# A change to a kernel

A Trainium2 kernel in raw Bass. Each change is traced through the code before it is run; then its result is given, and at the end why.

## The inputs

From the reference program:

~~~python
kernel_name = 'mk_decoder_preln_d4_seqx_r8_b63dd3'
~~~

The reference program's inputs, by name, type and shape:

~~~text
x: float32 [8, 128, 128]
ctx_1024: float32 [8, 128, 128]
mask_Bx1xSxS2_ik1: int32 [8, 1, 128, 128]
L0_attn_Wi: float32 [128, 128]
L0_attn_Wf: float32 [128, 128]
L0_attn_Wg: float32 [128, 128]
L0_attn_Wo: float32 [128, 128]
L0_attn_ni: float32 [128]
L0_attn_nf: float32 [128]
L0_attn_ng: float32 [128]
L0_attn_no: float32 [128]
L0_attn_nout: float32 [128]
L0_xattn_Wq: float32 [128, 128]
L0_xattn_Wk: float32 [128, 128]
L0_xattn_Wv: float32 [128, 128]
L0_xattn_Wo: float32 [128, 128]
L0_xattn_q_norm_w: float32 [8]
L0_xattn_k_norm_w: float32 [8]
L0_ffn_Wg: float32 [128, 8]
L0_ffn_bg: float32 [8]
L0_ffn_We: float32 [8, 128, 128]
L0_ffn_be: float32 [8, 128]
L1_attn_WQ: float32 [128, 128]
L1_attn_WK: float32 [128, 128]
L1_attn_WV: float32 [128, 128]
L1_attn_WO: float32 [128, 128]
L1_xattn_Wq: float32 [128, 128]
L1_xattn_bq: float32 [128]
L1_xattn_Wkv: float32 [128, 256]
L1_xattn_bkv: float32 [256]
L1_xattn_Wo: float32 [128, 128]
L1_xattn_bo: float32 [128]
L1_ffn_Wg: float32 [128, 6]
L1_ffn_bg: float32 [6]
L1_ffn_W1: float32 [6, 128, 256]
L1_ffn_b1: float32 [6, 256]
L1_ffn_W2: float32 [6, 256, 128]
L1_ffn_b2: float32 [6, 128]
L2_attn_Wq: float32 [128, 128]
L2_attn_Wk: float32 [128, 128]
L2_attn_Wv: float32 [128, 128]
L2_attn_Wo: float32 [128, 128]
L2_attn_omega: float32 [128, 64]
L2_attn_W1: float32 [128, 512]
L2_attn_b1: float32 [512]
L2_attn_W2: float32 [512, 128]
L2_attn_b2: float32 [128]
L2_attn_gamma: float32 [128]
L2_attn_beta: float32 [128]
L2_xattn_Wq: float32 [128, 128]
L2_xattn_bq: float32 [128]
L2_xattn_Wk: float32 [128, 128]
L2_xattn_bk: float32 [128]
L2_xattn_Wv: float32 [128, 128]
L2_xattn_bv: float32 [128]
L2_xattn_Wo: float32 [128, 128]
L2_xattn_bo: float32 [128]
L2_ffn_gate_w: float32 [16, 128]
L2_ffn_w_gate: float32 [16, 128, 64]
L2_ffn_w_up: float32 [16, 128, 64]
L2_ffn_w_down: float32 [16, 64, 128]
L2_ffn_sw_gate: float32 [128, 64]
L2_ffn_sw_up: float32 [128, 64]
L2_ffn_sw_down: float32 [64, 128]
L3_attn_W_KQV: float32 [384, 128]
L3_attn_W_O: float32 [128, 128]
L3_xattn_Wk: float32 [128, 128]
L3_xattn_Wv: float32 [128, 128]
L3_xattn_bv: float32 [128]
L3_xattn_Wq: float32 [128, 128]
L3_xattn_bq: float32 [128]
L3_xattn_Wo: float32 [128, 128]
L3_xattn_bo: float32 [128]
L3_ffn_routing_token: float32 [128]
L3_ffn_light_gamma: float32 [128]
L3_ffn_light_w1: float32 [128, 64]
L3_ffn_light_b1: float32 [64]
L3_ffn_light_w2: float32 [64, 128]
L3_ffn_light_b2: float32 [128]
L3_ffn_heavy_gamma: float32 [128]
L3_ffn_heavy_w1: float32 [128, 512]
L3_ffn_heavy_b1: float32 [512]
L3_ffn_heavy_w2: float32 [512, 128]
L3_ffn_heavy_b2: float32 [128]
~~~

## The kernel

This version passes the check below. Parts that the changes do not touch are left out, as marked.

~~~python
from contextlib import ExitStack
import numpy as np
import concourse.bass as bass
from concourse import mybir
F32 = mybir.dt.float32
BF16 = mybir.dt.bfloat16
I32 = mybir.dt.int32
ALU = mybir.AluOpType
ACT = mybir.ActivationFunctionType
AX = mybir.AxisListType
P = 128
B = 8
GB = 4
GROUPS = B // GB
W4 = GB * P
H = 16
HD = P // H
HG = 4
VW = 32
E0, E1, E2, K2 = 8, 6, 16, 8
HID1 = 256
HE2 = 64
MH, MD = 2, 64
MAGIC = 12582912.0
NEG = -1.0e30
LAYERS = ["pre", "L0a", "L0x", "L0f", "L1a", "L1x", "L1f", "L2a", "L2x", "L2f", "L3a", "L3x", "L3f"]
DESCENT = 50
ROUND = 6
PICKED = float(min(128 * 9 // 8, P))
STAGES = len(LAYERS) - 1
# ... lines 31 to 47 left out
ROWS = [("ni", P), ("nf", P), ("ng", P), ("nout", P), ("no", P), ("qn", HD), ("kn", HD), ("bg0", E0), ("bg1", E1),
        ("L1x_bv", P), ("L1x_bo", P), ("L2a_b2", P), ("L2x_bv", P), ("L2x_bo", P), ("L3x_bv", P), ("L3x_bo", P),
        ("L3f_lb2", P), ("L3f_hb2", P), ("L3f_rt", P)]
COLS = [("L1x_bq", 1), ("L1x_bk", 1), ("L2x_bq", 1), ("L2x_bk", 1), ("L3x_bq", 1), ("L1f_b1", 2 * E1),
        ("L2a_b1", 4), ("gamma", 1), ("beta", 1), ("L3f_lg", 1), ("L3f_lb1", 1), ("L3f_hg", 1), ("L3f_hb1", 4)]
CONSTS = [("ident", P), ("heads", HG), ("c0", HD), ("s0", HD), ("c3", HD), ("s3", HD), ("keepT", P), ("tri", E0 * E0), ("ident3", E2)]
BCONSTS = [("identb", P), ("causalb", P), ("alibi0", H * P), ("alibi1", H // 2 * P), ("alibi2", H // 2 * P)]
def offsets(plan):
    at, out = 0, {}
    for name, n in plan:
        out[name] = (at, n)
        at += n
    return out, at
WPLAN = weight_plan()
WOFF, NW = offsets([x for v in WPLAN.values() for x in v])
ROFF, NR = offsets(ROWS)
COFF, NC = offsets(COLS)
KOFF, NK = offsets(CONSTS)
BOFF, NB = offsets(BCONSTS)
def weave(*programs):
    at = [next(p, None) for p in programs]
    while any(a is not None for a in at):
        i = min((a, i) for i, a in enumerate(at) if a is not None)[1]
        at[i] = next(programs[i], None)
def build(nc, x_d, ctx_d, mask_d, w_d, r_d, c_d, k_d, b_d, out_d, marks):
    stack = ExitStack()
    known = dict(marks)
    def sb(name, shape, dt=F32):
        return stack.enter_context(nc.sbuf_tensor(name, shape, dt))
# ... lines 77 to 103 left out
            def own(name, shape, dt=F32):
                return sb(f"{name}{g}", shape, dt)
# ... lines 106 to 143 left out
    ps = stack.enter_context(nc.psum_tensor("ps", [P, 8 * 512], F32))
    def banks_of(g):
        def bank(i, n=1):
            return ps[:, (4 * g + i) * 512:(4 * g + i + n) * 512]
        return bank
    all_banks = ps[:, :].rearrange("p (b c) -> p b c", c=512)
    def pair(g, half):
        return all_banks[:, 4 * g + 2 * half:4 * g + 2 * half + 2, :]
    def heads_of(pr2):
        return pr2.rearrange("p i (j k) -> p i j k", j=HG)
    def w(name, rows=P):
        at, n = WOFF[name]
        return wt[0:rows, at:at + n]
    def row(name, rows=P):
        at, n = ROFF[name]
        return rowt[0:rows, at:at + n]
    def col(name, i=0, rows=P):
        return colt[0:rows, COFF[name][0] + i:COFF[name][0] + i + 1]
    def const(name):
        at, n = KOFF[name]
        return kt[:, at:at + n]
    def four(t):
        return t.rearrange("p (b d) -> p b d", b=GB)
    ident = const("ident")
    def bconst(name):
        at, n = BOFF[name]
        return bt[:, at:at + n]
# ... lines 171 to 173 left out
    loaded = {n: stack.enter_context(nc.semaphore(f"loaded_{n}"))
              for n in list(WPLAN) + ["rows", "consts", "alibi", "x0", "x1", "ctx0", "ctx1", "mask0", "mask1"]}
    stored = stack.enter_context(nc.semaphore("stored"))
    descent = stack.enter_context(nc.semaphore("descent_step"))
    semaphores = {f"pre_{e}": stack.enter_context(nc.semaphore(f"pre_{e}")) for e in ("tensor", "vector", "gpsimd")}
    semaphores |= {f"{l}_{e}{g}": stack.enter_context(nc.semaphore(f"{l}_{e}{g}"))
                   for l in LAYERS[1:] for e in ("tensor", "vector", "scalar", "gpsimd") for g in range(GROUPS)}
    class Steps:
        def __init__(self, who, group=None):
            self.who, self.group, self.count = who, group, {}
        def begin(self, layer):
            self.layer = layer
            self.sem = f"{layer}_{self.who}" + ("" if self.group is None else str(self.group))
        def step(self, name=None):
            n = self.count[self.sem] = self.count.get(self.sem, 0) + 1
            if name is not None:
                marks[self.group, f"{self.layer}.{name}"] = (self.sem, n)
            return semaphores[self.sem], 1
        def at(self, name, group=None):
            g = None if name.startswith("pre.") else self.group if group is None else group
            sem, n = known.get((g, name), ("pre_vector", 1))
            return semaphores[sem], n
        def last(self, back=0):
            return semaphores[self.sem], self.count[self.sem] - back
    def beat(turn, k=0):
        return 30 + 10 * turn + k
    SCALES = {l: float(P if l == "L2x" else HD) ** -0.5 for l in ("L0x", "L1a", "L1x", "L2x", "L3a")}
    UNITS = 2 * GB
    HH = H // 2
    LEAD = 3
    LAST_BIAS = {"L1x": "L1x_bo", "L2a": "L2a_b2", "L2x": "L2x_bo", "L3x": "L3x_bo", "L3f": "L3f_lb2"}
    def keys_of(t, b):
        return t.KT[:, b * P:(b + 1) * P].unsqueeze(1).to_broadcast([P, HG, P])
    def own_head():
        return const("heads").unsqueeze(2).to_broadcast([P, HG, P])
    block = stack.enter_context(nc.Block())
    @block.sync
    def _(sp):
        def load_weights(l):
            at = WOFF[WPLAN[l][0][0]][0]
            n = sum(c for _, c in WPLAN[l])
            sp.dma_start(wt[:, at:at + n], w_d[:, at:at + n]).then_inc(loaded[l], 16)
        sp.dma_start(tiles[0].x[:, :, :], x_d[0:GB, :, :].rearrange("b p d -> p b d")).then_inc(loaded["x0"], 16)
        sp.dma_start(tiles[1].x[:, :, :], x_d[GB:B, :, :].rearrange("b p d -> p b d")).then_inc(loaded["x1"], 16)
        sp.dma_start(rowt[:, :], r_d.to_broadcast([P, NR])).then_inc(loaded["rows"], 16)
# ... lines 219 to 232 left out
        for g in range(GROUPS):
            sp.wait_ge(*s[g].at(f"{LAYERS[STAGES]}.x"))
            sp.dma_start(out_d[g * GB:(g + 1) * GB, :, :].rearrange("b p d -> p b d"), tiles[g].x[:, :, :]).then_inc(stored, 16)
        sp.wait_ge(stored, 16 * GROUPS)
    @block.gpsimd
    def _(pool):
        p = Steps("gpsimd")
        p.begin("pre")
        pool.memset(negh[:, :], -0.5).then_inc(*p.step("negh"))
        pool.memset(ones[:, :], 1.0).then_inc(*p.step("ones"))
        pool.memset(magic[:, 0:1], MAGIC).then_inc(*p.step())
        pool.memset(magic[:, 1:2], -MAGIC).then_inc(*p.step())
        pool.memset(tiny[:, :], 1e-10).then_inc(*p.step())
        for t in tiles:
            pool.memset(t.vaug[:, :, :, :], 1.0).then_inc(*p.step("vaug"))
            pool.memset(t.vv[:, :, :, :], 1.0).then_inc(*p.step("vv"))
        pool.memset(rt_k[:, :], 1.0 / PICKED).then_inc(*p.step("rt_k"))
        pool.wait_ge(*p.last())
        def program(g):
            s, t = Steps("gpsimd", g), tiles[g]
            def rsqrt(out, src, name):
                pool.wait_ge(*s.at(f"{s.layer}.{name}"))
                pool.tensor_tensor(out, src, negh[:, :], ALU.pow).then_inc(*s.step(name + "_r"))
            def spread_keys(n, l):
                first = 0 if l in ("L1x", "L2x") else 1
                for b in range(first, GB):
                    yield n, ((1 + b if first == 0 else 19) if b < 2 else beat(2 * (b - 2) + g))
                    if b == first:
                        pool.wait_ge(*s.at(f"{l}.KT"))
                        if l == "L0x":
                            for other in range(GROUPS):
                                pool.wait_ge(*s.at("L0x.qrot", other))
                        if first == 0:
                            for other in range(GROUPS):
                                pool.wait_ge(*s.at(f"{l}.xn", other))
                    if b >= 2:
                        pool.wait_ge(*s.at(f"{l}.S{b - 2}"))
                    pool.tensor_tensor(t.KTm[:, b % 2, :, :], keys_of(t, b), own_head(), ALU.mult).then_inc(*s.step(f"keys{b}"))
                    if b == 1:
                        yield from add_bias(n, 19, l)
            def add_bias(n, phase, l):
                if l in LAST_BIAS:
                    yield n, phase
                    pool.wait_ge(*s.at(f"{l}.xn"))
                    pool.tensor_tensor(t.x[:, :, :], t.x[:, :, :], row(LAST_BIAS[l]).unsqueeze(1).to_broadcast([P, GB, P]), ALU.add)\
                        .then_inc(*s.step("xb"))
            for n, l in enumerate(LAYERS[1:STAGES + 1]):
                s.begin(l)
                yield n, 0
                rsqrt(t.rs[:, :], t.ve[:, :], "var")
                if l == "L0a":
                    for k, name in ((2, "ms"), (11, "ms1"), (12, "ms2")):
                        yield n, k
                        rsqrt(t.s4b[:, 0:GB], t.s4[:, 0:GB], name)
                        if g == GROUPS - 1 and k == 2:
                            yield n, 6
                            pool.wait_ge(*p.at("pre.gss"))
                            pool.tensor_tensor(gsc[:, 1:2], gsc[:, 0:1], negh[0:E2, 0:1], ALU.pow).then_inc(*p.step("gss_r"))
                if l in ("L2a", "L3x"):
                    yield from add_bias(n, 4, l)
# ... lines 293 to 297 left out
                if l == "L0f":
                    for e in range(2, E0, 2):
                        yield n, 22 + 4 * e
                        pool.wait_ge(*s.at(f"L0f.x{e}.{GB - 1}"))
                        if e > 2:
                            pool.wait_ge(*s.last())
                        pool.tensor_tensor(t.hid[:, 0, :], t.hid[:, 0, :], t.hid[:, e // 2, :], ALU.add).then_inc(*s.step(f"sum{e}"))
                if l in ("L2f", "L3f"):
                    yield n, 2
# ... lines 307 to 310 left out
    def _(pe):
        def mm(out, lhsT, rhs, start=True, stop=True, **k):
            return pe.matmul(out, lhsT, rhs, start=start, stop=stop, **k)
# ... lines 314 to 316 left out
        def program(g):
            s, t, bank = Steps("tensor", g), tiles[g], banks_of(g)
            x, xn, xnT, ctxT, QT, KT, pr, PT, hid = t.x, t.xn, t.xnT, t.ctxT, t.QT, t.KT, t.pr, t.PT, t.hid
            def seq(bk, b):
                return bank(bk)[:, b * P:(b + 1) * P]
            def turn_rows(bk, src, name):
                for b in range(GB):
                    ins = pe.transpose(seq(bk, b), src[:, b, :], ident)
                ins.then_inc(*s.step(name))
            def project_rows(bk, srcT, weight, name):
                for b in range(GB):
                    ins = mm(seq(bk, b), srcT[:, b * P:(b + 1) * P], weight)
                ins.then_inc(*s.step(name))
            def project_cols(bk, srcT, weight, name):
                mm(bank(bk), weight, srcT[:, :]).then_inc(*s.step(name))
            def attend(n, l):
                def masked(b, r):
                    out = bank(r)
                    if l == "L1x":
                        odd = out.rearrange("p (j k) -> p j k", j=HG)[:, 1::2, :]
                        mm(out, identb, alibi0[:, HG * r:HG * r + HG, :], stop=False)
                        mm(odd, identb, alibi1[:, 2 * r:2 * r + 2, :], start=False, stop=False)
                        mm(odd, identb, alibi2[:, 2 * r:2 * r + 2, :], start=False, stop=False)
                    else:
                        mask = t.dmask[:, b, :] if l == "L2x" else causalb
                        mm(out, identb, mask.unsqueeze(1).to_broadcast([P, HG, P]), stop=False)
                def scores(b):
                    pe.wait_ge(*s.at(f"{l}.keys{b}"))
                    for i in range(GB):
                        r = 32 * i
                        ins = mm(bank(i), QT[r:r + 32, b * P:(b + 1) * P], t.KTm[r:r + 32, b % 2, :, :], start=False, tile_position=(r, 0))
                    ins.then_inc(*s.step(f"S{b}"))
                def turned(u):
                    pe.wait_ge(*s.at(f"{l}.sub{u}"))
                    for j in range(HH):
                        ins = pe.transpose(heads_of(pair(g, u % 2))[:, j // HG, j % HG, :], pr[:, (u % 2) * HH + j, :], ident)
                    ins.then_inc(*s.step(f"T{u}"))
                def weighted(u):
                    b, half = divmod(u, 2)
                    pe.wait_ge(*s.at(f"{l}.exp{u}"))
                    for j in range(HH):
                        at = 32 * (j % HG)
                        ins = mm(bank(2 * half)[at:at + 32, j // HG * P:(j // HG + 1) * P], t.vaug[:, b, HH * half + j, :], PT[:, half * HH + j, :],
                                 tile_position=(0, at))
                    ins.then_inc(*s.step(f"O{u}"))
                def back(b):
                    for i in range(GB):
                        ins = pe.transpose(seq((b + 1) % GB, i), t.ot[b][:, i * P:(i + 1) * P], ident)
                    ins.then_inc(*s.step(f"OR{b}"))
# ... lines 366 to 408 left out
            def out_proj(n, l, weight):
                yield n, (beat(2 * GB - 1, 8) if g == 0 else 130)
                pe.wait_ge(*s.at(f"{l}.co{GB - 1}"))
                turn_rows(3 * g, t.co, "coTp")
                yield n, (beat(2 * GB + 1, 1) if g == 0 else 131)
                pe.wait_ge(*s.at(f"{l}.coT"))
                project_rows(3 - 3 * g, t.coT, weight, "y")
            def gates(bk, weight, n):
                for b in range(GB):
                    ins = mm(bank(bk)[:, b * n:(b + 1) * n], xnT[:, b * P:(b + 1) * P], weight)
                ins.then_inc(*s.step("lg"))
            def turn_keys():
                pe.wait_ge(*s.at("L0a.x"))
                pe.wait_ge(*s.at("L0x.krot"))
                turn_rows(1, t.td, "KTp")
            def turn_gates(n, l, k):
                yield n, 12
                pe.wait_ge(*s.at(f"{l}.gw"))
                for b in range(GB):
                    ins = pe.transpose(bank(3)[0:k, b * P:(b + 1) * P], t.gw[:, b, 0:k], ident)
                ins.then_inc(*s.step("gwTp"))
            def gate_bias(n, l, k, bias, phase):
                yield n, phase
                pe.wait_ge(*s.at(f"{l}.gwT"))
                for b in range(GB):
                    ins = mm(seq(3, b), t.gwTT[0:k, b * P:(b + 1) * P], bias)
                ins.then_inc(*s.step("gb"))
            for n, l in enumerate(LAYERS[1:STAGES + 1]):
                s.begin(l)
                if l != "L0a":
                    yield n, 0
                    if g == 0:
                        pe.wait_ge(loaded[l], 16)
                if l in ("L0x", "L1x", "L2x", "L3x"):
                    if l == "L0x":
                        pe.wait_ge(*s.at("L0a.kraw"))
                    else:
                        project_cols(1, ctxT, w(f"{l}_wk"), "k")
                    project_rows(2, ctxT, w(f"{l}_wv"), "v")
                if l == "L2a" and g == 0:
                    yield n, 0.5
                    pe.wait_ge(loaded["L2a"], 16)
                    for m in range(2):
                        for h in range(MH):
                            r = slice(MD * h, MD * h + MD)
                            ins = mm(seq(h, m), w(f"L2a_w{'qk'[m]}")[r, :], w("L2a_om")[r, :], tile_position=(MD * h, 0))
                    ins.then_inc(*s.step("zwp"))
                if l not in ("L0a", "L3f"):
                    yield n, 2
                    pe.wait_ge(*s.at(f"{l}.xn"))
                    turn_rows(3, xn, "xnTp")
                if l == "L0a":
                    yield n, 2
                    pe.wait_ge(loaded[f"ctx{g}"], 16)
                    turn_rows(3, t.cin, "cTp")
                    yield n, 4
                    pe.wait_ge(*s.at("L0a.q3"))
                    pe.wait_ge(*s.at("L0a.q3a"))
                    for j in range(3):
                        for b in range(GB):
                            ins = pe.transpose(seq(j, b), t.ta[:, j * GB + b, :], ident)
                    ins.then_inc(*s.step("q3Tp"))
                    if g == 0:
                        pe.wait_ge(*s.at("L0a.ctxT", 1))
                        pe.wait_ge(*p.at("pre.ones"))
                        pe.wait_ge(*p.at("pre.wabs"))
                        mm(ps[:, 7 * 512:7 * 512 + 4], ones[:, :], wabs[:, :]).then_inc(*p.step("wsum"))
# ... lines 476 to 536 left out
                if l == "L0f":
                    yield n, 4
                    pe.wait_ge(*s.at("L0f.xnT"))
                    gates(3, w("L0f_wg"), E0)
                    for e in range(E0):
                        yield n, (5 if e < 3 else 10 + 4 * e)
                        if e >= 3:
                            pe.wait_ge(*s.at(f"L0f.x{e - 3}.{GB - 1}"))
                        for b in range(GB):
                            ins = mm(seq(e % 3, b), xnT[:, b * P:(b + 1) * P], w("L0f_we")[:, e * P:(e + 1) * P])
# ... lines 547 to 551 left out
                if l == "L1f":
                    yield n, 4
                    pe.wait_ge(*s.at("L1f.xnT"))
                    gates(3, w("L1f_wg"), E1)
                    def hidden(e):
                        for c in range(2):
                            k = 2 * e + c
                            if k >= 2:
                                pe.wait_ge(*s.at(f"L1f.h{k - 2}"))
                            mm(bank(c), w("L1f_w1")[:, k * P:(k + 1) * P], xnT[:, :]).then_inc(*s.step(f"a{k}"))
                    yield n, 10
# ... lines 563 to 565 left out
                    for e in range(E1):
# ... lines 567 to 569 left out
                        yield n, 22 + 4 * e
                        pe.wait_ge(*s.at(f"L1f.h{2 * e + 1}"))
                        if e:
                            pe.wait_ge(*s.at(f"L1f.x{e - 1}.{GB - 1}"))
                        for b in range(GB):
                            for c in range(2):
# ... lines 576 to 579 left out
                    def features(m, b):
                        return bank(2 * m, 2)[:, MH * b * P:MH * (b + 1) * P]
# ... lines 582 to 630 left out
                if l == "L2f":
                    yield n, 4
                    pe.wait_ge(*s.at("L2f.xnT"))
                    gates(3, gwT[:, :], E2)
                    def gate_up(c):
                        if c:
                            pe.wait_ge(*s.at(f"L2f.mul{c - 1}"))
                        r = P if c < 8 else HE2
                        mm(bank(0)[0:r, :], w("L2f_wg")[:, c * P:(c + 1) * P] if c < 8 else w("L2f_sg"), xnT[:, :]).then_inc(*s.step(f"g{c}"))
                        mm(bank(1)[0:r, :], w("L2f_wu")[:, c * P:(c + 1) * P] if c < 8 else w("L2f_su"), xnT[:, :]).then_inc(*s.step(f"u{c}"))
# ... lines 641 to 643 left out
                    yield n, 16
                    pe.wait_ge(*s.at("L2f.gws"))
                    gwsTp = bank(2).bitcast(BF16)
                    for b in range(GB):
                        ins = pe.transpose(gwsTp[0:3 * E2, b * P:(b + 1) * P], t.gws[:, b, :, :].rearrange("p s e -> p (s e)"), identb)
                    ins.then_inc(*s.step("gwsTp"))
                    yield n, 18
                    pe.wait_ge(*s.at("L2f.gwsT"))
                    for c in range(10):
                        yield n, 20 + 4 * c
                        if c < 8:
                            if c:
                                pe.wait_ge(*s.at(f"L2f.act{c - 1}"))
                            mm(bank(2), pairs[:, c * P:(c + 1) * P], t.gwsT[:, :]).then_inc(*s.step(f"spread{c}"))
                        if c >= 1:
                            d = c - 1
                            r = P if d < 8 else HE2
                            pe.wait_ge(*s.at(f"L2f.act{d}" if d < 8 else "L2f.mul8"))
                            for b in range(GB):
                                ins = mm(seq(3, b), hid[0:r, d % 4, b * P:(b + 1) * P],
# ... lines 664 to 668 left out
                if l == "L3x":
                    yield n, 4
                    pe.wait_ge(*s.at("L3x.xnT"))
                    project_cols(0, xnT, w("L3x_wq"), "q")
                    yield n, 6
                    pe.wait_ge(*s.at("L3x.QT"))
                    pe.wait_ge(*s.at("L3x.KT"))
                    for b in range(GB):
                        ins = mm(seq(3, b), QT[:, b * P:(b + 1) * P], KT[:, b * P:(b + 1) * P])
                    ins.then_inc(*s.step("S"))
                    yield n, 10
                    pe.wait_ge(*s.at("L3x.p"))
                    turn_rows(0, pr, "Tp")
                    yield n, 12
                    pe.wait_ge(*s.at("L3x.V"))
                    pe.wait_ge(*s.at("L3x.PT"))
                    for b in range(GB):
                        ins = mm(seq(1, b), t.tc[:, b, :], PT[:, b, :])
                    ins.then_inc(*s.step("O"))
                    yield n, 14
                    pe.wait_ge(*s.at("L3x.coT"))
                    project_rows(2, t.coT, w("L3x_wo"), "y")
                if l == "L3f":
# ... lines 692 to 728 left out
    def _(act):
# ... lines 730 to 733 left out
        def program(g):
            s, t, bank = Steps("scalar", g), tiles[g], banks_of(g)
            QT, KT, pr, PT, hid, tc = t.QT, t.KT, t.pr, t.PT, t.hid, t.tc
            def read(out, src, need, name):
                act.wait_ge(*s.at(f"{s.layer}.{need}"))
                act.activation(out, src, ACT.Copy).then_inc(*s.step(name))
            def rounded(k, name):
                act.wait_ge(*s.at(f"L0a.{name}_s"))
                for i in range(k - k // 3, k):
                    act.activation(t.ta[:, i, :], t.ta[:, i, :], ACT.Identity, scale=t.s12b[:, i:i + 1], bias=magic[:, 0:1]).then_inc(*s.step(name + "a"))
            def logarithm(m, need):
                part = slice(m * GB * H, (m + 1) * GB * H)
                act.wait_ge(*s.at(need))
                act.activation(t.y2[:, part], t.v2[:, part], ACT.Ln, bias=tiny[:, 0:1], scale=1.0 / HD).then_inc(*s.step("log"))
            def inverse_root(m, name):
                part = slice(m * GB * H, (m + 1) * GB * H)
                act.wait_ge(*s.last())
                act.activation(t.y2[:, part], t.y2[:, part], ACT.Exp, scale=-0.5).then_inc(*s.step(name))
            def values():
                act.wait_ge(*s.at(f"{s.layer}.v"))
                V = bank(2).rearrange("p (b h d) -> p b h d", b=GB, h=H)
                act.activation(t.vaug[:, :, :, 0:HD], V, ACT.Copy).then_inc(*s.step("vaug"))
            def attend(n, l):
                def exponentials(u):
                    half = u % 2
                    act.wait_ge(*s.at(f"{l}.T{u}"))
                    if u >= 2:
                        act.wait_ge(*s.at(f"{l}.O{u - 2}"))
                    act.activation(PT[:, half * HH:(half + 1) * HH, :].rearrange("p (i j) k -> p i j k", i=2), heads_of(pair(g, half)),
                                   ACT.Exp, scale=SCALES[l]).then_inc(*s.step(f"exp{u}"))
                def weighted_out(u):
                    b, half = divmod(u, 2)
                    read(t.ot[b][:, 2 * half * P:2 * (half + 1) * P], bank(2 * half)[:, 0:2 * P], f"O{u}", f"OT{u}")
                for b in range(GB):
                    turn = 2 * b + g
                    yield n, beat(turn - 1, 5)
                    exponentials(2 * b)
                    yield n, beat(turn, 0)
                    exponentials(2 * b + 1)
                    weighted_out(2 * b)
                    weighted_out(2 * b + 1)
                yield n, (beat(2 * GB - 1, 8) if g == 0 else 130)
                read(t.coT[:, :], bank(3 * g), "coTp", "coT")
            for n, l in enumerate(LAYERS[1:STAGES + 1]):
                s.begin(l)
                if l in ("L1x", "L2x", "L3x"):
                    yield n, 1
                    act.wait_ge(*s.at(f"{l}.k"))
                    if l == "L3x":
                        act.activation(KT, bank(1), ACT.Copy).then_inc(*s.step("KT"))
                    else:
                        act.activation(KT, bank(1), ACT.Identity, bias=col(f"{l}_bk")).then_inc(*s.step("KT"))
                if l == "L0x":
                    yield n, 0.2
                    logarithm(1, "L0a.kv")
                    yield n, 0.4
                    inverse_root(1, "kroot")
                    yield n, 1
                    values()
                if l == "L2a" and g == 0:
                    yield n, 0.5
                    act.wait_ge(*s.at("L2a.zwp"))
                    act.activation(zw[:, :].rearrange("p (m h k) -> p m h k", m=2, h=MH),
                                   bank(0, MH).rearrange("p (h c) -> p h c", h=MH)[:, :, 0:2 * P].rearrange("p h (m k) -> p m h k", m=2), ACT.Copy, scale=float(MD) ** -0.25).then_inc(*s.step("zw"))
                yield n, 2
                if l not in ("L0a", "L3f"):
                    read(t.xnT[:, :], bank(3), "xnTp", "xnT")
                if l == "L0a":
                    read(t.ctxT[:, :], bank(3), "cTp", "ctxT")
                    yield n, 3
                    rounded(12, "q3")
                    yield n, 4.5
                    act.wait_ge(*s.at("L0a.q3Tp"))
                    act.activation(t.qT3, bank(0, 3).rearrange("p (j n) -> p j n", j=3), ACT.Identity, bias=magic[:, 1:2]).then_inc(*s.step("q3i"))
                    yield n, 7
                    act.wait_ge(*s.at("L0a.ndeq"))
                    act.wait_ge(*s.at("L0a.ifg"))
                    for b in range(GB):
                        act.activation(tc[:, b, :], bank(1)[:, b * P:(b + 1) * P], ACT.Exp, scale=t.ndeq[:, b:b + 1]).then_inc(*s.step("ef"))
                    yield n, 8
                    act.wait_ge(*s.at("L0a.u"))
                    act.activation(t.tb, four(bank(0)), ACT.Square).then_inc(*s.step("i2"))
                    act.activation(t.ta[:, GB:2 * GB, :], t.td[:, :, :], ACT.Square).then_inc(*s.step("u2"))
# ... lines 817 to 859 left out
                if l in ("L0f", "L1f"):
# ... lines 861 to 864 left out
                    if l == "L1f":
                        for i in range(2):
                            yield n, 11
                            act.wait_ge(*s.at(f"L1f.a{i}"))
                            act.activation(hid[:, i, :], bank(i), ACT.Gelu, bias=col("L1f_b1", i)).then_inc(*s.step(f"h{i}"))
                    if l == "L1f":
                        yield n, 13
                        read(t.gwTT[0:k, :], bank(3)[0:k, :], "gwTp", "gwT")
                if l == "L0f":
                    act.wait_ge(*s.at("L0f.gw"))
                    for e in range(0, E0, 2):
                        yield n, 21 + 4 * e
                        if e == 2:
                            read(t.gwTT[0:k, :], bank(3)[0:k, :], "gwTp", "gwT")
                            yield n, 30
                        act.wait_ge(*s.at(f"L0f.e{e}"))
                        for b in range(GB):
                            act.activation(hid[:, e // 2, b * P:(b + 1) * P], bank(e % 3)[:, b * P:(b + 1) * P], ACT.Copy,
                                           scale=t.gw[:, b, e:e + 1]).then_inc(*s.step(f"x{e}.{b}"))
                if l == "L1f":
                    for i in range(2, 2 * E1):
                        e, c = divmod(i, 2)
                        yield n, 16 + 4 * e
                        act.wait_ge(*s.at(f"L1f.a{i}"))
                        if e >= 2:
                            act.wait_ge(*s.at(f"L1f.e{e - 2}"))
                        act.activation(hid[:, 2 * (e % 2) + c, :], bank(c), ACT.Gelu, bias=col("L1f_b1", i)).then_inc(*s.step(f"h{i}"))
                if l == "L2a":
# ... lines 893 to 914 left out
                if l == "L2f":
                    yield n, 6
                    act.wait_ge(*s.at("L2f.lgs"))
                    act.activation(t.lgm[:, :, :], t.lgm[:, :, :], ACT.Exp, scale=-1.0).then_inc(*s.step("lge"))
                    for c in range(9):
# ... lines 920 to 923 left out
                        yield n, ((7, 10, 14)[c] if c < LEAD else 21 + 4 * (c - LEAD))
                        act.wait_ge(*s.at(f"L2f.g{c}"))
                        act.activation(hid[0:r, 4 + c % 2, :], bank(0)[0:r, :], ACT.Silu).then_inc(*s.step(f"silu{c}"))
                if l == "L3x":
                    yield n, 5
                    act.wait_ge(*s.at("L3x.q"))
                    act.activation(QT, bank(0), ACT.Identity, bias=col("L3x_bq")).then_inc(*s.step("QT"))
                    yield n, 8
                    act.wait_ge(*s.at("L3x.sub"))
                    act.activation(pr[:, 0:GB, :], pr[:, 0:GB, :], ACT.Exp, scale=float(P) ** -0.5).then_inc(*s.step("exp"))
                    yield n, 11
# ... lines 935 to 937 left out
                if l == "L3f":
                    yield n, 3
                    act.wait_ge(*s.at("L3f.xn"))
                    act.wait_ge(*s.at("L3f.ms_r"))
                    for b in range(GB):
                        act.activation(tc[:, b, :], t.xn[:, b, :], ACT.Copy, scale=t.s4b[:, b:b + 1]).then_inc(*s.step("xr"))
                    if g == GROUPS - 1:
                        yield n, 3.5
# ... lines 946 to 963 left out
    def _(dve):
        def wide(v, n=P):
            return v.unsqueeze(2).to_broadcast([P, v.shape[1], n])
        def over(v, n=GB):
            return v.unsqueeze(1).to_broadcast([P, n, v.shape[1]])
# ... lines 969 to 1006 left out
        def program(g):
# ... lines 1008 to 1010 left out
            def variance(src, eps, name):
                for b in range(GB):
                    dve.bn_stats(t.st[:, b, :], src[:, b, :]).then_inc(*s.step())
                for b in range(GB):
                    dve.wait_ge(*s.last(GB - 1))
                    dve.bn_aggr(t.mv[:, b, :], t.st[:, b, :]).then_inc(*s.step())
                dve.wait_ge(*s.last())
                dve.tensor_scalar(t.ve[:, :], t.mv[:, :, 1], eps, None, ALU.add).then_inc(*s.step(name))
            def square_norm(mul, add, op):
                dve.wait_ge(*s.at(f"{s.layer}.var_r"))
                dve.tensor_tensor(s4[:, 0:GB], t.rs[:, :], t.rs[:, :], ALU.mult).then_inc(*s.step())
                dve.wait_ge(*s.last())
                dve.tensor_tensor(s4[:, 0:GB], s4[:, 0:GB], t.mv[:, :, 1], ALU.mult).then_inc(*s.step())
                dve.wait_ge(*s.last())
                dve.tensor_scalar(s4[:, 0:GB], s4[:, 0:GB], mul, add, ALU.mult, op).then_inc(*s.step("ms"))
            def squares(src):
                for b in range(GB):
                    dve.scalar_tensor_tensor(tb[:, b, :], src[:, b, :], 1.0, src[:, b, :], ALU.mult, ALU.mult,
                                             accum_out=s4[:, b:b + 1]).then_inc(*s.step())
                dve.wait_ge(*s.last())
            def mean_square(src, eps, name):
                squares(src)
                dve.tensor_scalar(s4[:, 0:GB], s4[:, 0:GB], 1.0 / P, eps, ALU.mult, ALU.add).then_inc(*s.step(name))
            def by_rms(dst, src, weight=None):
                for b in range(GB):
                    if weight is None:
                        dve.tensor_scalar(dst[:, b, :], src[:, b, :], s4b[:, b:b + 1], None, ALU.mult).then_inc(*s.step())
                    else:
                        dve.scalar_tensor_tensor(dst[:, b, :], src[:, b, :], s4b[:, b:b + 1], row(weight), ALU.mult, ALU.mult).then_inc(*s.step())
                dve.wait_ge(*s.last())
            def rounded(k, name):
                for i in range(k - k // 3):
                    dve.tensor_scalar(ta[:, i, :], ta[:, i, :], s12b[:, i:i + 1], MAGIC, ALU.mult, ALU.add).then_inc(*s.step(name))
            def scale_of(k, factor, name):
                dve.wait_ge(*s.last())
                dve.tensor_scalar(s12[:, 0:k], s12[:, 0:k], 1e-5, None, ALU.max).then_inc(*s.step())
                dve.wait_ge(*s.last())
                dve.reciprocal(s12b[:, 0:k], s12[:, 0:k]).then_inc(*s.step())
                dve.wait_ge(*s.last())
                every = s12b[:, 0:k].rearrange("p (j b) -> p j b", b=GB)
                dve.scalar_tensor_tensor(every, every, 127.0, over(factor, k // GB), ALU.mult, ALU.mult).then_inc(*s.step(name + "_s"))
                dve.wait_ge(*s.last())
                rounded(k, name)
            def mean_of_heads(m, name):
                part = t.v2[:, m * GB * H:(m + 1) * GB * H]
                dve.tensor_reduce(part, ta[:, m * GB:m * GB + GB, :].rearrange("p b (h d) -> p (b h) d", h=H), AX.X, ALU.add).then_inc(*s.step(name))
            def rotate(v, cos, sin, out, name, swap):
                h = GB * H
                tmp = ta[:, 8:12, :].rearrange("p b (h d) -> p (b h) d", h=H)
                o = out[:, :, :].rearrange("p b (h d) -> p (b h) d", h=H)
                dve.tensor_tensor(o, v, cos.unsqueeze(1).to_broadcast([P, h, HD]), ALU.mult).then_inc(*s.step())
                one, two = (slice(0, HD // 2), slice(HD // 2, HD)) if swap == "half" else (slice(0, HD, 2), slice(1, HD, 2))
                for a, b in ((one, two), (two, one)):
                    dve.tensor_tensor(tmp[:, :, a], v[:, :, b], sin[:, a].unsqueeze(1).to_broadcast([P, h, HD // 2]), ALU.mult).then_inc(*s.step())
                dve.wait_ge(*s.last())
                dve.tensor_tensor(out[:, :, :], out[:, :, :], ta[:, 8:12, :], ALU.add).then_inc(*s.step(name))
                dve.wait_ge(*s.last())
            def first_keys(l):
                dve.wait_ge(*s.at(f"{l}.KT"))
                dve.tensor_tensor(t.KTm[:, 0, :, :], keys_of(t, 0), own_head(), ALU.mult).then_inc(*s.step("keys0"))
            def attend(n, l):
                def normal():
                    dve.wait_ge(*s.at(f"{l}.OR1"))
                    O = all_banks[:, 4 * g + 1:4 * g + GB, :].rearrange("p b (h d) -> p b h d", h=H)
                    dve.reciprocal(t.rc3[:, :, :], O[:, :, :, HD]).then_inc(*s.step())
                    dve.wait_ge(*s.last())
                    dve.tensor_tensor(t.co[:, 0:GB - 1, :].rearrange("p b (h d) -> p b h d", h=H), O[:, :, :, 0:HD],
                                      t.rc3[:, :, :].unsqueeze(3).to_broadcast([P, GB - 1, H, HD]), ALU.mult).then_inc(*s.step(f"co{GB - 2}"))
                def normal_last():
                    dve.wait_ge(*s.at(f"{l}.OR{GB - 1}"))
                    O = bank(0).rearrange("p (h d) -> p h d", h=H)
                    dve.reciprocal(t.rc[:, :], O[:, :, HD]).then_inc(*s.step())
                    dve.wait_ge(*s.last())
                    dve.tensor_tensor(t.co[:, GB - 1, :].rearrange("p (h d) -> p h d", h=H), O[:, :, 0:HD],
                                      wide(t.rc[:, :], HD), ALU.mult).then_inc(*s.step(f"co{GB - 1}"))
# ... lines 1086 to 1109 left out
            def add(n, l, bk, need="y", name="x", phase=200):
                yield n, phase
                dve.wait_ge(*s.at(f"{l}.{need}"))
                if l in LAST_BIAS:
                    dve.wait_ge(*s.at(f"{l}.xb"))
                dve.tensor_tensor(x[:, :, :], four(bank(bk)), x[:, :, :], ALU.add).then_inc(*s.step(name))
                dve.wait_ge(*s.last())
            def top2(n, l, k, bias):
                yield n, 6
                dve.wait_ge(*s.at(f"{l}.lg"))
                L = lg[:, :, 0:k]
# ... lines 1121 to 1127 left out
                tri = const("tri").rearrange("p (a c) -> p a c", a=E0)[:, 0:k, 0:k]
                dve.tensor_tensor(gt[:, :, 0:k, 0:k], other, mine, ALU.is_gt).then_inc(*s.step())
                dve.tensor_tensor(eq[:, :, 0:k, 0:k], other, mine, ALU.is_equal).then_inc(*s.step())
                dve.wait_ge(*s.last())
                for b in range(GB):
# ... lines 1133 to 1150 left out
            def mix(n, l, experts, banks, phase):
# ... lines 1152 to 1154 left out
                    for b in range(GB):
                        dve.wait_ge(*s.last(GB - 1))
                        dve.scalar_tensor_tensor(x[:, b, :], bank(banks[e])[:, b * P:(b + 1) * P], gw[:, b, e:e + 1], x[:, b, :],
                                                 ALU.mult, ALU.add).then_inc(*s.step(f"x{e}.{b}"))
                    if e == experts[len(experts) // 2 - 1]:
                        yield n, phase(e) + 1
                        dve.wait_ge(*s.last())
                        dve.wait_ge(*s.at(f"{l}.gb"))
                        dve.tensor_tensor(x[:, :, :], four(bank(3)), x[:, :, :], ALU.add).then_inc(*s.step())
                        dve.wait_ge(*s.last())
                dve.wait_ge(*s.last())
                if l == "L0f":
                    yield n, 199
                    dve.wait_ge(*s.at(f"L0f.sum{E0 - 2}"))
                    dve.tensor_tensor(x[:, :, :], four(t.hid[:, 0, :]), x[:, :, :], ALU.add).then_inc(*s.step())
                    dve.wait_ge(*s.last())
            for n, l in enumerate(LAYERS[1:STAGES + 1]):
                s.begin(l)
                yield n, 0
                if l == "L0a":
                    dve.wait_ge(loaded[f"x{g}"], 16)
                variance(x, 1e-5, "var")
                yield n, 1
                dve.wait_ge(*s.at(f"{l}.var_r"))
                for b in range(GB):
                    dve.tensor_scalar(xn[:, b, :], x[:, b, :], t.mv[:, b, 0:1], t.rs[:, b:b + 1], ALU.subtract, ALU.mult).then_inc(*s.step("xn"))
                if l == "L0a":
                    yield n, 2
                    dve.wait_ge(*s.last())
                    mean_square(xn[:, :, :], 1e-8, "ms")
                    yield n, 3
                    dve.wait_ge(loaded["rows"], 32)
                    for j, nm in enumerate(("ni", "nf", "ng")):
                        dve.tensor_tensor(ta[:, j * GB:(j + 1) * GB, :], xn[:, :, :], over(row(nm)), ALU.mult).then_inc(*s.step())
                    dve.wait_ge(*s.last())
                    dve.tensor_reduce(s12[:, 0:12], ta, AX.X, ALU.max, apply_absolute_value=True).then_inc(*s.step())
                    dve.wait_ge(*s.last())
                    dve.wait_ge(*s.at("L0a.ms_r"))
                    each = s12[:, 0:12].rearrange("p (j b) -> p j b", b=GB)
                    dve.tensor_tensor(each, each, over(s4b[:, 0:GB], 3), ALU.mult).then_inc(*s.step())
                    scale_of(12, s4b[:, 0:GB], "q3")
# ... lines 1196 to 1210 left out
                    I = four(bank(0))
# ... lines 1212 to 1235 left out
                    def variance_of(total, eps, name):
                        dve.wait_ge(*s.last())
                        dve.tensor_tensor(var, f, f, ALU.mult).then_inc(*s.step())
                        dve.wait_ge(*s.last())
                        dve.scalar_tensor_tensor(var, var, 1.0 / P, total, ALU.mult, ALU.mult).then_inc(*s.step())
                        dve.wait_ge(*s.last())
                        dve.tensor_scalar(var, var, eps, None, ALU.add).then_inc(*s.step(name))
# ... lines 1243 to 1274 left out
                    def rotate_keys():
                        raw = ta[:, GB:2 * GB, :].rearrange("p b (h d) -> p (b h) d", h=H)
                        dve.wait_ge(*s.at("L0x.kroot"))
                        dve.tensor_tensor(raw, td[:, :, :].rearrange("p b (h d) -> p (b h) d", h=H),
                                          wide(t.y2[:, GB * H:2 * GB * H], HD), ALU.mult).then_inc(*s.step())
                        dve.wait_ge(*s.last())
                        rotate(raw, cw[1][:, :], sw[1][:, :], td, "krot", "half")
# ... lines 1282 to 1312 left out
                if l == "L2a":
                    def feature(m):
                        dve.wait_ge(*s.at(f"L2a.ze{m}"))
                        dve.tensor_scalar(pr[:, 8 * m:8 * m + 8, :], pr[:, 8 * m:8 * m + 8, :], float(P) ** -0.5, 1e-6, ALU.mult, ALU.add).then_inc(*s.step(f"phi{m}"))
                    for m in range(2):
                        yield n, 7 + 2 * g + m + (1 if g == 1 and m == 1 else 0)
                        dve.wait_ge(*s.at(f"L2a.z{m}"))
                        Z = bank(2 * m, 2).rearrange("p (h k) -> p h k", k=P)
# ... lines 1321 to 1333 left out
                    O = bank(0, MH).rearrange("p (h c) -> p h c", h=MH)[:, :, 0:GB * (MD + 1)].rearrange("p h (b d) -> p h b d", b=GB)
# ... lines 1335 to 1342 left out
                    dve.wait_ge(*s.at("L2a.y"))
                    dve.tensor_tensor(tc[:, :, :], four(bank(3)), xn[:, :, :], ALU.add).then_inc(*s.step())
                    dve.wait_ge(*s.last())
                    variance(tc, 1e6, "var2")
# ... lines 1347 to 1351 left out
                if l == "L2f":
                    yield n, 2
                    square_norm(float(P), 1e-24, ALU.max)
                    yield n, 5
                    dve.wait_ge(*s.at("L2f.ms_r"))
                    dve.wait_ge(*s.at("L2f.lg"))
                    dve.tensor_tensor(lgm[:, :, :], bank(3)[:, 0:GB * E2].rearrange("p (b e) -> p b e", b=GB),
                                      wide(s4b[:, 0:GB], E2), ALU.mult).then_inc(*s.step("lgs"))
                    def times_up(c):
                        r = P if c < 8 else HE2
                        dve.wait_ge(*s.at(f"L2f.silu{c}"))
                        dve.wait_ge(*s.at(f"L2f.u{c}"))
                        if c >= 4:
                            dve.wait_ge(*s.at(f"L2f.down{c - 4}"))
                        dve.tensor_tensor(hid[0:r, c % 4, :], bank(1)[0:r, :], hid[0:r, 4 + c % 2, :], ALU.mult)\
                           .then_inc(*s.step(f"mul{c}"))
                    yield n, 7
                    times_up(0)
                    yield n, 8
                    dve.wait_ge(*s.at("L2f.lge"))
                    dve.tensor_scalar(lg[:, :, :], lgm[:, :, :], 1.0, None, ALU.add).then_inc(*s.step())
                    dve.wait_ge(*s.last())
# ... lines 1374 to 1398 left out
                    for c in range(8):
                        yield n, 22 + 4 * c
                        dve.wait_ge(*s.at(f"L2f.spread{c}"))
                        dve.wait_ge(*s.at(f"L2f.mul{c}"))
                        dve.tensor_tensor(hid[:, c % 4, :], bank(2), hid[:, c % 4, :], ALU.mult).then_inc(*s.step(f"act{c}"))
                        if c + LEAD < 9:
                            times_up(c + LEAD)
                    yield from add(n, l, 3, "down8")
                if l == "L3x":
                    yield n, 3
                    dve.wait_ge(*s.at("L3x.v"))
                    dve.tensor_tensor(tc[:, :, :], four(bank(2)), over(row("L3x_bv")), ALU.add).then_inc(*s.step("V"))
                    yield n, 7
                    dve.wait_ge(*s.at("L3x.S"))
                    S = four(bank(3))
                    dve.tensor_reduce(s4[:, 0:GB], S, AX.X, ALU.max).then_inc(*s.step())
                    dve.wait_ge(*s.last())
                    dve.tensor_tensor(pr[:, 0:GB, :], S, wide(s4[:, 0:GB]), ALU.subtract).then_inc(*s.step("sub"))
                    yield n, 9
                    dve.wait_ge(*s.at("L3x.exp"))
                    dve.tensor_reduce(s4[:, 0:GB], pr[:, 0:GB, :], AX.X, ALU.add).then_inc(*s.step())
                    dve.wait_ge(*s.last())
# ... lines 1421 to 1425 left out
                if l == "L3f":
# ... lines 1427 to 1463 left out
                    dve.wait_ge(*s.at("L3f.y"))
                    dve.wait_ge(*s.at("L3f.rf", GROUPS - 1))
                    for b in range(GB):
                        dve.scalar_tensor_tensor(x[:, b, :], bank(2)[:, b * P:(b + 1) * P], rt_f[:, g * GB + b:g * GB + b + 1], tc[:, b, :],
# ... lines 1468 to 1470 left out
def constants():
    f = np.float32
    k = np.zeros((P, NK), f)
    def put(name, v):
        k[:, KOFF[name][0]:KOFF[name][0] + KOFF[name][1]] = v
# ... lines 1476 to 1493 left out
    put("tri", np.tile((e[None, :] < e[:, None]).astype(f).reshape(1, -1), (P, 1)))
    bf = mybir.dt.np(BF16)
    kb = np.zeros((P, NB), bf)
    def putb(name, v):
        kb[:, BOFF[name][0]:BOFF[name][0] + BOFF[name][1]] = v
# ... lines 1499 to 1512 left out
    def put(name, v):
        at, n = WOFF[name]
        w[0:v.shape[0], at:at + n] = v
# ... lines 1516 to 1564 left out
        at, n = COFF[name]
# ... lines 1566 to 1568 left out
def kernel(**inputs):
# ... lines 1570 to 1577 left out
    for _ in range(2):
        nc = _bacc.Bacc("TRN2", target_bir_lowering=False, num_devices=1)
        args = [nc.dram_tensor("in_" + n, v.shape, mybir.dt.from_np(v.dtype), kind="ExternalInput").ap() for n, v in arrays.items()]
        out = nc.dram_tensor("out_0", (B, P, P), F32, kind="ExternalOutput").ap()
# ... lines 1582 to 1585 left out
~~~

## The check

Each version is built for the chip and then run in the instruction-level simulator with its race detector on. The run must end, and the outputs must be finite and agree with the reference within bounds. A version can fail by a data race, a semaphore race, a deadlock, NaN or inf, wrong values, a read of memory that it has not written, or a refusal by the build. The simulator fills memory that was never written with NaN and refuses most reads of bytes that still belong to an earlier tile.

## Change 1, to the kernel above

~~~diff
--- before.py
+++ after.py
@@ -197,6 +197,7 @@
             return semaphores[self.sem], self.count[self.sem] - back
     def beat(turn, k=0):
         return 30 + 10 * turn + k
+    BEHIND = {"L0f": 5.5, "L1x": 4.5, "L1f": 10.5, "L2f": 5.5, "L3x": 4.5}
     SCALES = {l: float(P if l == "L2x" else HD) ** -0.5 for l in ("L0x", "L1a", "L1x", "L2x", "L3a")}
     UNITS = 2 * GB
     HH = H // 2
@@ -263,8 +264,7 @@
                             for other in range(GROUPS):
                                 pool.wait_ge(*s.at("L0x.qrot", other))
                         if first == 0:
-                            for other in range(GROUPS):
-                                pool.wait_ge(*s.at(f"{l}.xn", other))
+                            pool.wait_ge(*s.at(f"{l}.xn"))
                     if b >= 2:
                         pool.wait_ge(*s.at(f"{l}.S{b - 2}"))
                     pool.tensor_tensor(t.KTm[:, b % 2, :, :], keys_of(t, b), own_head(), ALU.mult).then_inc(*s.step(f"keys{b}"))
@@ -443,6 +443,8 @@
                     if l == "L0x":
                         pe.wait_ge(*s.at("L0a.kraw"))
                     else:
+                        if l in BEHIND:
+                            yield ((n - 1, beat(2 * GB + 1, 3)) if g == 0 else (n, 3))
                         project_cols(1, ctxT, w(f"{l}_wk"), "k")
                     project_rows(2, ctxT, w(f"{l}_wv"), "v")
                 if l == "L2a" and g == 0:
@@ -454,7 +456,7 @@
                             ins = mm(seq(h, m), w(f"L2a_w{'qk'[m]}")[r, :], w("L2a_om")[r, :], tile_position=(MD * h, 0))
                     ins.then_inc(*s.step("zwp"))
                 if l not in ("L0a", "L3f"):
-                    yield n, 2
+                    yield n, (BEHIND[l] if g and l in BEHIND else 2)
                     pe.wait_ge(*s.at(f"{l}.xn"))
                     turn_rows(3, xn, "xnTp")
                 if l == "L0a":
@@ -777,7 +779,10 @@
             for n, l in enumerate(LAYERS[1:STAGES + 1]):
                 s.begin(l)
                 if l in ("L1x", "L2x", "L3x"):
-                    yield n, 1
+                    if l in BEHIND:
+                        yield ((n - 1, beat(2 * GB + 1, 3)) if g == 0 else (n, 3))
+                    else:
+                        yield n, 1
                     act.wait_ge(*s.at(f"{l}.k"))
                     if l == "L3x":
                         act.activation(KT, bank(1), ACT.Copy).then_inc(*s.step("KT"))
@@ -795,7 +800,7 @@
                     act.wait_ge(*s.at("L2a.zwp"))
                     act.activation(zw[:, :].rearrange("p (m h k) -> p m h k", m=2, h=MH),
                                    bank(0, MH).rearrange("p (h c) -> p h c", h=MH)[:, :, 0:2 * P].rearrange("p h (m k) -> p m h k", m=2), ACT.Copy, scale=float(MD) ** -0.25).then_inc(*s.step("zw"))
-                yield n, 2
+                yield n, (BEHIND[l] if g and l in BEHIND else 2)
                 if l not in ("L0a", "L3f"):
                     read(t.xnT[:, :], bank(3), "xnTp", "xnT")
                 if l == "L0a":
@@ -1170,11 +1175,12 @@
                     dve.wait_ge(*s.last())
             for n, l in enumerate(LAYERS[1:STAGES + 1]):
                 s.begin(l)
-                yield n, 0
+                early = g == 0 and l in BEHIND
+                yield ((n - 1, beat(2 * GB + 1, 1)) if early else (n, 0))
                 if l == "L0a":
                     dve.wait_ge(loaded[f"x{g}"], 16)
                 variance(x, 1e-5, "var")
-                yield n, 1
+                yield ((n - 1, beat(2 * GB + 1, 5)) if early else (n, 1))
                 dve.wait_ge(*s.at(f"{l}.var_r"))
                 for b in range(GB):
                     dve.tensor_scalar(xn[:, b, :], x[:, b, :], t.mv[:, b, 0:1], t.rs[:, b:b + 1], ALU.subtract, ALU.mult).then_inc(*s.step("xn"))
~~~

### Trace

1. The hunks in order.
   - New table `BEHIND`: L0f 5.5, L1x 4.5, L1f 10.5, L2f 5.5, L3x 4.5.
   - Pool `spread_keys`: for L1x and L2x, the wait on both groups' `xn` becomes a wait on the own group's `xn`. This stands before writes of `t.KTm`.
   - PE key and value projections for L1x and L3x: a new yield before `project_cols(1, ...)`, namely `(n - 1, beat(2 * GB + 1, 3))` for g = 0 and `(n, 3)` for g = 1. Banks 1 and 2 of the group.
   - PE `turn_rows(3, xn, "xnTp")`: group 1 moves from phase 2 to the `BEHIND` phase. Bank 3.
   - ACT reading of `L1x.k` and `L3x.k` into `KT`: moves from `(n, 1)` to the same pair of phases.
   - ACT `xnT` read: group 1 moves to the `BEHIND` phase.
   - DVE variance and `xn`: group 0 moves to `(n - 1, 121)` and `(n - 1, 125)` in the `BEHIND` layers.

   No shape, buffer or semaphore is new.

2. How phases become queue order. `weave` holds one pending yield per group, takes `min((a, i) ...)`, then runs that group up to its next yield. A yield takes effect only once the program reaches it, so a small phase placed after a large one cannot pull code ahead of the large one. `beat(turn, k)` is 30 + 10·turn + k. With GB = 4, `beat(2 * GB + 1, 3)` = 30 + 90 + 3 = 123, and k = 1 and 5 give 121 and 125. Layer indices: L0a 0, L0x 1, L0f 2, L1a 3, L1x 4, L1f 5, L2a 6, L2x 7, L2f 8, L3a 9, L3x 10, L3f 11.

3. Pool hunk. Could dropping the other group's `xn` leave `KTm` unordered? The lines kept are `pool.wait_ge(*s.at(f"{l}.KT"))` and the own `xn`. `t.KTm` and `t.KT` are reached through the group's tile, though the allocation lines are left out, so any sharing between groups cannot be read. The own group's previous scores precede its `x`, hence its `xn`. On the printed lines no missing order shows. This point stays minor and partly unseen.

4. PE hunk, group 0, layer L1x (n = 4). The code before the new yield is unchanged:
   `if l != "L0a": yield n, 0` and then `pe.wait_ge(loaded[l], 16)`.
   Group 0 therefore first offers (4, 0). Only after that is chosen does it offer (3, 123). When (4, 0) is chosen, group 1 has no pending yield below (4, 0). So everything PE does for group 1 with n = 3 is already in the queue. Then (3, 123) is the minimum and runs at once: the `k` and `v` matmuls of group 0 come after all of L1a of both groups. On PE, the early phase moves nothing ahead of layer 3.

5. What PE puts last in L1a for group 1. `out_proj` yields `(n, 130)` for g = 1, waits on `co3` and does `turn_rows(3 * g, t.co, "coTp")`. It then yields `(n, 131)`, executes `pe.wait_ge(*s.at(f"{l}.coT"))` and projects `y`. The PE queue is therefore: group 0 at 108 (`coTp`), group 0 at 121 (`y`), group 1 at 130 (`coTp`), group 1 at 131 (wait for `L1a.coT` of group 1, then `y`), then group 0 at (4, 0) and `L1x.k`. The call itself is in a left-out line; L1a has an entry in `SCALES`, which the printed `attend` reads, so L1a is an attention layer of this form.

6. ACT hunk, group 0, layer L1x. Here nothing stands before the new yield: after `s.begin(l)` the first statement for L1x is `yield ((n - 1, beat(2 * GB + 1, 3)) if g == 0 else (n, 3))`. The previous yield of group 0 on ACT is the end of `attend` for L1a, `beat(2 * GB - 1, 8)` = 108. So group 0 offers (3, 123) directly.
   Group 1 on ACT in L1a: b = 0 has turn 1, phases 35 and 40; b = 1 has turn 3, 55 and 60; b = 3 has turn 7, 95 and 100; then phase 130 with `read(t.coT[:, :], bank(3 * g), "coTp", "coT")`.
   Minimum order gives group 0 coT at 108, group 0 `act.wait_ge(*s.at("L1x.k"))` at 123, and group 1 `coT` at 130.

7. Does that close a cycle? ACT at 123 waits for group 0's `L1x.k`, incremented by PE's `project_cols`. By step 5 PE reaches it only after `pe.wait_ge` on group 1's `L1a.coT`. That increment is made by ACT's `read` at 130, behind the wait at 123 on the same queue. The Trainium skill's PSUM page states that the ScalarE queue is strict FIFO, so the read cannot pass the blocked one. On PE, its TensorE page states that matmuls start and complete in program order, with only weight loads pulled ahead; the `k` matmul cannot overtake the blocked `y` matmuls. ACT waits on PE and PE waits on ACT.

8. Might the wait be met some other way? `at` looks up `known[(0, "L1x.k")]`, which names `L1x_tensor0` with the count of the `k` step. That count is the first step of group 0's PE program in L1x, `s.begin` having just set a fresh semaphore, so the need is 1. No other engine increments `L1x_tensor0`. The fallback `("pre_vector", 1)` applies only to an unknown mark, as in the first of the two builds; the second build knows it. The wait is real.

9. Was the old order free of this? The old ACT yield was (4, 1), after group 1's (3, 130). PE's `k` at (4, 0) then followed a `coT` that ACT had already queued. The cycle is therefore new.

10. L3x (n = 10) follows L3a (n = 9), also in `SCALES`. The same pair appears: ACT at (9, 123) waits for `L3x.k`, PE emits it after (10, 0). The fault would recur, but L1x comes first.

11. DVE hunk. With the default phase 200 of `add`, (3, 121) would run immediately after group 0's `add`: variance, then the wait on `var_r`. Pool's `rsqrt` for L1x waits only on `var`. If the hidden call passes another phase, the variance still reads `x` after `dve.wait_ge(*s.last())` in `add`. This hunk closes.

12. Group 1 phases. PE `k`/`v` at (4, 3), ACT `KT` at (4, 3), PE `xnTp` at 4.5, ACT `xnT` at 4.5: the order matches on both queues. Pool's `keys0` of group 1 waits on that `KT`, which needs no later Pool step on the printed lines.

13. Weighing. The PE/ACT cycle at the boundary L1a to L1x is fixed in program order and holds on every schedule. The Pool sharing question is only possible and comes later. The remaining uncertainty is the hidden call of `out_proj` and `attend` for L1a. The forecast is that the run stops there, with ACT waiting for `L1x.k` and PE for group 1's `L1a.coT`.

Verdict before the run: it deadlocks (chance of passing: 4 in 100).

### Result

The version deadlocked.

~~~text
DeadlockException: Deadlock detected!
simulate(): machine quiescent with 65 timeline(s) still parked — deadlock:
  core 0 I-1439: parked on SemWait { wait: SyncWait { sync_type: semaphore, id: 155, ant_name: Some("L1a_scalar1"), wait_mode: sem_ge_imm, wait_value: Some(21), wait_reg: None }, receive_overhead_ns: 29 }
  core 0 I-170: parked on SemWait { wait: SyncWait { sync_type: semaphore, id: 161, ant_name: Some("L1x_vector1"), wait_mode: sem_ge_imm, wait_value: Some(9), wait_reg: None }, receive_overhead_ns: 35 }
  core 0 I-4000: parked on SemWait { wait: SyncWait { sync_type: semaphore, id: 158, ant_name: Some("L1x_tensor0"), wait_mode: sem_ge_imm, wait_value: Some(1), wait_reg: None }, receive_overhead_ns: 8 }
[cut]
~~~

## Trying a fix

Step 7 of the trace holds: `L1x_tensor0` at 1 is ACT's wait for `k`; `L1a_scalar1` at 21 is likely PE's for `coT`. `L1x_vector1` at 9 is Pool's dependent wait for `var` (4+4+1). PE's leading `yield n, 0` must move early for L1x and L3x.

~~~diff
--- before.py
+++ after.py
@@ -437,5 +437,5 @@
                 s.begin(l)
                 if l != "L0a":
-                    yield n, 0
+                    yield ((n - 1, beat(2 * GB + 1, 3)) if g == 0 and l in ("L1x", "L3x") else (n, 0))
                     if g == 0:
                         pe.wait_ge(loaded[l], 16)
~~~

PE now queues group 0's `k` and `v` at 123, before group 1's waits at 130 and 131, so ACT's wait at 123 can end. Banks 1 and 2 are free by then: `coTp` has waited for `co3`, and `y` uses bank 3. No count changes. The left-out weight loads, the left-out phases of DVE and the narrower Pool wait before `KTm` may still hide a deadlock or a race. A pass is more likely than not. Chance of passing: 69 in 100.

The patched version passed the check.

The run confirms that the patched order completes and passes the check; the patched version was not run on a chip. The patch cures the fault and gives up no part of the change. It covers L3x as well, though neither the L3x half nor the narrowed Pool wait was tested alone. For group 0 the inner PE yield now repeats the outer phase and has no effect. The tries rightly say likely where the `L1a_scalar1` count rests on left-out lines.

## Why change 1 failed

The deciding rule is in `weave`: a phase orders only what its program has already reached. A yield to an earlier phase therefore takes effect on ACT, where nothing stands before it, and is void on PE, where `yield n, 0` does. Before the change, ACT's own (4, 1) kept its wait behind group 1's read. The Trainium skill's PSUM page calls the ScalarE queue strict FIFO and says that matmuls start in program order, so a chip would hang too (not run).

The trace in hindsight. Steps 4 to 7 decided it and hold: (4, 0) before (3, 123) on PE, 123 before 130 on ACT. Step 8's need of 1 is the printed `wait_value`.

Step 5 rested on L1a calling `out_proj` and `attend` in left-out lines; the parked `L1a_scalar1` wait supports that. Step 11 assumed a default phase that a hidden call might change, and the message does not settle it. Step 10's repeat at L3x was not reached in the failing version; the patched version moves that PE yield too.

Step 3's open question about the narrowed Pool wait remains in the patched version, and the check raised nothing there.

To carry over. When a yield is given an earlier phase in one engine's woven program, check that no later-phased yield stands before it in the producing engine's program, and compare both real queue orders around the other group's steps.
